# A change to a kernel

A Trainium2 kernel in raw Bass. Each change is traced through the code before it is run; then its result is given, and at the end why.

## The inputs

From the reference program:

~~~python
kernel_name = 'mk_prb_d1_jaxref_r8_8197c9'
_drawn_inputs = setup_inputs
def setup_inputs(seed: int=0):
    np.random.seed(seed)
    _w = jnp.asarray
    def _L0_attn_setup():
        import jax, jax.numpy as jnp
        import numpy as np
        D_MODEL = 256
        H = 16
        D_K = D_MODEL // H
        key = jax.random.key(seed)
        ks = jax.random.split(key, 9)
        b, n, d = (2, 256, D_MODEL)
        s = 1.0 / np.sqrt(d)
        return {'x': jax.random.normal(ks[0], (b, n, d), jnp.float32), 'Wq': jax.random.normal(ks[1], (d, d), jnp.float32) * s, 'bq': jax.random.normal(ks[2], (d,), jnp.float32) * 0.01, 'Wk': jax.random.normal(ks[3], (d, d), jnp.float32) * s, 'bk': jax.random.normal(ks[4], (d,), jnp.float32) * 0.01, 'Wv': jax.random.normal(ks[5], (d, d), jnp.float32) * s, 'bv': jax.random.normal(ks[6], (d,), jnp.float32) * 0.01, 'Wo': jax.random.normal(ks[7], (d, d), jnp.float32) * s, 'bo': jax.random.normal(ks[8], (d,), jnp.float32) * 0.01}
    _L0_attn_in = _L0_attn_setup()
    def _L0_ffn_setup():
        import jax, jax.numpy as jnp
        import numpy as np
        H = 256
        E = 16
        K = 4
        I = 176
        IS = 176 * 2
        B, S = (1, 128)
        key = jax.random.key(seed)
        ks = jax.random.split(key, 9)
        scale = 0.02
        return {'hidden_states': jax.random.normal(ks[0], (B, S, H), dtype=jnp.float32), 'gate_w': jax.random.normal(ks[1], (E, H), dtype=jnp.float32) * scale, 'w_gate': jax.random.normal(ks[2], (E, H, I), dtype=jnp.float32) * scale, 'w_up': jax.random.normal(ks[3], (E, H, I), dtype=jnp.float32) * scale, 'w_down': jax.random.normal(ks[4], (E, I, H), dtype=jnp.float32) * scale, 'sw_gate': jax.random.normal(ks[5], (H, IS), dtype=jnp.float32) * scale, 'sw_up': jax.random.normal(ks[6], (H, IS), dtype=jnp.float32) * scale, 'sw_down': jax.random.normal(ks[7], (IS, H), dtype=jnp.float32) * scale}
    _L0_ffn_in = _L0_ffn_setup()
    _d = {'L0_attn_x': _L0_attn_in['x'], 'L0_attn_Wq': _L0_attn_in['Wq'], 'L0_attn_bq': _L0_attn_in['bq'], 'L0_attn_Wk': _L0_attn_in['Wk'], 'L0_attn_bk': _L0_attn_in['bk'], 'L0_attn_Wv': _L0_attn_in['Wv'], 'L0_attn_bv': _L0_attn_in['bv'], 'L0_attn_Wo': _L0_attn_in['Wo'], 'L0_attn_bo': _L0_attn_in['bo'], 'L0_ffn_gate_w': _L0_ffn_in['gate_w'], 'L0_ffn_w_gate': _L0_ffn_in['w_gate'], 'L0_ffn_w_up': _L0_ffn_in['w_up'], 'L0_ffn_w_down': _L0_ffn_in['w_down'], 'L0_ffn_sw_gate': _L0_ffn_in['sw_gate'], 'L0_ffn_sw_up': _L0_ffn_in['sw_up'], 'L0_ffn_sw_down': _L0_ffn_in['sw_down']}
    _x0 = _d['L0_attn_x']
    _d['L0_attn_x'] = jax.random.normal(jax.random.fold_in(jax.random.key(seed), 1), (4, 1024, 256), dtype=_x0.dtype)
    del _x0
    return _d
def setup_inputs(seed=0):
    import zlib
    import numpy as np
    out = dict(_drawn_inputs(seed))
    spreads = {}
    factors = {'L0_attn_bq': 64.0,
     'L0_attn_bk': 64.0,
     'L0_attn_bv': 36.409,
     'L0_attn_bo': 39.848,
     'L0_ffn_gate_w': 8.0,
     'L0_ffn_w_gate': 8.0,
     'L0_ffn_w_up': 8.0,
     'L0_ffn_w_down': 7.998,
     'L0_ffn_sw_gate': 2.907,
     'L0_ffn_sw_up': 2.878,
     'L0_ffn_sw_down': 2.875,
     'L0_attn_Wq': 3.5,
     'L0_attn_Wk': 3.512,
     'L0_attn_Wv': 2.761}
    for name, (base, spread) in spreads.items():
        noise = np.random.default_rng([zlib.crc32(name.encode()), seed]).standard_normal(out[name].shape)
        drawn = base * np.exp(spread * noise) if base else spread * noise
        out[name] = jnp.asarray(drawn.astype(out[name].dtype))
    for name, factor in factors.items():
        out[name] = (out[name] * factor).astype(out[name].dtype)
    return out
~~~

## The kernel

This version passes the check below. Parts that the changes do not touch are left out, as marked.

~~~python
from contextlib import ExitStack
import concourse.bass as bass
from concourse import mybir
F32 = mybir.dt.float32
F16 = mybir.dt.float16
BF16 = mybir.dt.bfloat16
I32 = mybir.dt.int32
U32 = mybir.dt.uint32
ALU = mybir.AluOpType
ACT = mybir.ActivationFunctionType
AX = mybir.AxisListType
P = 128
XS = 64.0
WS = 256.0
# ... lines 15 to 23 left out
def token_mixer_with_experts(nc, x, wq, bq, wk, bk, wv, bv, wo, bo,
                             gate_w, w_gate, w_up, w_down, sw_gate, sw_up, sw_down, out):
    B, N, D = x.shape
    T = B * N
    E, _, I = w_gate.shape
    SH = sw_gate.shape[1] // I
    EW = E + SH
    H, DK = 16, D // 16
    TOPK = 4
    HC = D // P
    IP = I // 2
    TT = T // P
    CH = 512
    NCH = T // CH
    TPC = CH // P
    HG = H // 4
    NG = B * HG
    KT = N // P
    QC = N // CH
    UT = T * TOPK // P + E
# ... lines 44 to 59 left out
    with keep:
        def alloc(ctx):
            def sb(name, shape, dt=F32):
                return ctx.enter_context(nc.sbuf_tensor(name, shape, dt))
            def ps(name, shape, dt=F32):
                return ctx.enter_context(nc.psum_tensor(name, shape, dt))
            def sem(name):
                return ctx.enter_context(nc.semaphore(name))
            return sb, ps, sem
        sb, _, sem = alloc(keep)
        ident16 = sb("ident16", [P, P], F16)
        idh = sb("idh", [P, 2, P], BF16)
        ident = sb("ident", [P, P])
        gu_w = sb("gu_w", [P, EW, 2, HC, 2 * I], F16)
        dn_w = sb("dn_w", [IP, EW, 2, 2, D], F16)
# ... lines 75 to 84 left out
        qk_in = [sem(f"qk_in{i}") for i in range(NB)]
        v_in = [sem(f"v_in{i}") for i in range(NB)]
        s = Kernel()
        s.x, s.wq, s.bq, s.wk, s.bk, s.wv, s.bv, s.wo = x, wq, bq, wk, bk, wv, bv, wo
        s.bo, s.gate_w, s.w_gate, s.w_up, s.w_down, s.sw_gate, s.sw_up, s.sw_down = bo, gate_w, w_gate, w_up, w_down, sw_gate, sw_up, sw_down
        s.xf, s.out, s.xrow_d, s.xcol_d, s.q_d, s.k_d, s.v_d, s.slot_d = xf, out, xrow_d, xcol_d, q_d, k_d, v_d, slot_d
        s.rsum_d, s.alloc, s.ident16, s.idh, s.ident, s.gu_w, s.dn_w, s.woP = rsum_d, alloc, ident16, idh, ident, gu_w, dn_w, woP
        s.maskq, s.keepk, s.logits, s.entry, s.slot_i, s.tile_e, s.B, s.N = maskq, keepk, logits, entry, slot_i, tile_e, B, N
# ... lines 93 to 99 stand in the diff
        attention_and_experts(nc, s)
class Kernel:
# ... lines 102 to 114 left out
def prepare(nc, s):
    D, E, HC, H, DK, TT, TPC, CH, NCH = s.D, s.E, s.HC, s.H, s.DK, s.TT, s.TPC, s.CH, s.NCH
    I, IP, HG, SH = s.I, s.IP, s.HG, s.SH
    MO = D // P
    assert SH == 2 and NCH % 2 == 0 and NCH >= 6 and s.QC == 2 and s.HG == 2 * MO
    with ExitStack() as ctx:
        sb, ps, sem = s.alloc(ctx)
# ... lines 122 to 124 left out
        gT32 = sb("gT32", [P, HC, E])
        g16 = sb("g16", [P, 2, HC, E], F16)
        bqk = sb("bqk", [P, 2, MO])
        bvb = sb("bvb", [P, D])
        gu = sb("gu_stage", [P, SH, HC, 2, I])
        dn = sb("dn_stage", [IP, SH, 2, D])
        X = sb("X", [P, 2, TPC, D])
        XN = sb("XN", [P, TPC, D])
        XR = sb("XR", [P, 2, TPC, 2, D], F16)
        XT = sb("XT", [P, 2, TPC, 2, HC, P], F16)
        st6 = sb("st6", [P, TPC, 6])
        mv = sb("mv", [P, TPC, 2])
        rv = sb("rv", [P, TPC])
        re_ = sb("re_", [P, TPC])
# ... lines 139 to 144 stand in the diff
        Vg = V[:, :, :].rearrange("p (g j h) e -> p g j h e", g=HG, j=TPC)
        tp = [ps(f"tp{i}", [P, 2, 4 * P], F16) for i in range(2)]
        qk = [ps(f"qk{i}", [P, CH]) for i in range(2)]
        vp = [ps(f"vp{i}", [P, 2, D]) for i in range(2)]
        lg = ps("lg", [P, TPC, E])
        gt = ps("gt", [P, HC, E])
        const_set = sem("const_set"); const_made = sem("const_made"); wo_clear = sem("wo_clear"); wo_in = sem("wo_in")
        gu_in = [sem(f"gu_in{i}") for i in range(SH)]; hi_made = sem("hi_made"); lo_made = sem("lo_made")
        w_in = sem("w_in"); w_scaled = sem("w_scaled"); b_in = sem("b_in"); w_hi = sem("w_hi"); w_lo = sem("w_lo"); v_ones = sem("v_ones"); k_ones = sem("k_ones"); half_made = sem("half_made"); b_scaled = sem("b_scaled")
# ... lines 154 to 160 stand in the diff
        xr_st = [sem("xr_st0"), sem("xr_st1")]; xt_st = [sem("xt_st0"), sem("xt_st1")]; qk_st = [sem(f"qk_st{i}") for i in range(4)]; v_st = sem("v_st")
        block = ctx.enter_context(nc.Block())
# ... lines 163 to 165 left out
            return t.rearrange("p o c n -> p (o c) n")
        def expert_parts(e):
# ... lines 168 to 173 stand in the diff
        def _(sp):
            for i, w in enumerate((s.wq, s.wk, s.wv)):
                sp.dma_start(w32[:, i], w.rearrange("(c p) n -> p c n", p=P)).then_inc(w_in, 16)
            sp.dma_start(g32[:, :], s.gate_w).then_inc(b_in, 16)
            for i, b in enumerate((s.bq, s.bk)):
# ... lines 179 to 183 left out
            sp.dma_start(bvb[:, :], s.bv.rearrange("(a n) -> a n", a=1).broadcast_to([P, D])).then_inc(b_in, 16)
# ... lines 185 to 190 left out
            def store_rows(c):
                sp.wait_ge(xlo, TPC * (c + 1))
                sp.dma_start(s.xrow_d[c * CH:(c + 1) * CH, :].rearrange("(j p) d -> p j d", p=P),
                             XR[:, c % 2].rearrange("p j a d -> p j (a d)")).then_inc(xr_st[c % 2], 16)
            def step(c):
# ... lines 196 to 215 left out
            for p in range(2):
                sp.wait_ge(xr_st[p], 8 * NCH)
                sp.wait_ge(xt_st[p], 8 * NCH)
            for i in range(4):
                sp.wait_ge(qk_st[i], 16 * NCH)
            sp.wait_ge(v_st, 16 * NCH)
        @block.gpsimd
        def _(pool):
            def load_x(c):
                if c >= 2:
# ... lines 226 to 235 stand in the diff
                pool.memset(t[:, :], 0.0)
            for t in (s.idh, s.maskq):
                pool.memset(t[:, :, :], 0.0)
            last = pool.memset(s.keepk[:, :], 3.0e38)
            last.then_inc(const_set, 1)
            pool.wait_ge(const_set, 1)
            for t in (s.ident16, s.ident):
# ... lines 243 to 251 stand in the diff
                pool.memset(s.Vs[:, b, s.KT * s.VW:], 0.0)
            pool.wait_ge(const_made, 1)
            def halves(t, compare, fill, sign):
                for e in range(2):
                    part = t[64 * e:64 * e + 64]
                    pool.affine_select(out=part, in_=part, compare_op=compare, fill=fill, base=0,
# ... lines 258 to 262 left out
            halves(s.idh, ALU.not_equal, 1.0, 1)
            halves(s.maskq, ALU.is_ge, MASKED, 1)
# ... lines 265 to 281 stand in the diff
        @block.scalar
        def _(act):
            def root(c):
                act.wait_ge(rv_done, c + 1)
                act.activation(rstd[:, :], rv[:, :], ACT.Sqrt, scale=XS * XS).then_inc(rstd_done, 1)
            def rows_high(c):
                for j in range(TPC):
                    act.wait_ge(xn_done, TPC * c + j + 1)
                    if j == 0 and c >= 2:
                        act.wait_ge(xr_st[c % 2], 16 * (c // 2))
                    act.activation(XR[:, c % 2, j, 0], XN[:, j], ACT.Copy).then_inc(xhi, 1)
            def columns(c):
                for j in range(TPC):
                    if j % 2 == 0:
                        act.wait_ge(turned, TPC * c + j + 2)
                    if j == 0 and c >= 2:
                        act.wait_ge(xt_st[c % 2], 16 * (c // 2))
# ... lines 299 to 309 stand in the diff
                    act.wait_ge(f2_done, 4 * c + i - 1)
                bias = bqk[:, i // 2, i % MO:i % MO + 1]
                act.activation(F[:, i % 2], qk[i % 2][:, :], ACT.Identity, scale=QS / (XS * WS), bias=bias)
                if c:
                    act.wait_ge(qk_st[i], 16 * c)
# ... lines 315 to 323 stand in the diff
                               scale=1.0 / (XS * WS)).then_inc(lg_out, 1)
# ... lines 325 to 336 stand in the diff
                    to = F[:, i, h * D:(h + 1) * D].rearrange("p (g e r j) -> p e g r j", g=HG, e=2, j=2)
                    of = w32[:, i, h].rearrange("p (g j e r) -> p e g r j", g=HG, e=2, j=2)
                    for e in range(2):
                        act.activation(to[:, e], of[:, e], ACT.Copy, scale=WS).then_inc(w_scaled, 1)
            for i in range(2):
# ... lines 342 to 363 stand in the diff
                    dve.bn_stats(st6[:, j], X[:, c % 2, j]).then_inc(stats, 1)
                if c:
                    dve.wait_ge(xn_done, TPC * c)
                for j in range(TPC):
                    dve.wait_ge(stats, TPC * c + j + 1)
                    dve.bn_aggr(mv[:, j], st6[:, j]).then_inc(aggr, 1)
                dve.wait_ge(aggr, TPC * (c + 1))
                dve.tensor_scalar(re_[:, :], mv[:, :, 1], LN_EPS, None, ALU.add).then_inc(ve_done, 1)
# ... lines 372 to 382 stand in the diff
                    dve.tensor_scalar(XN[:, j], X[:, c % 2, j], mv[:, j, 0:1], rfin[:, j:j + 1],
                                      ALU.subtract, ALU.mult).then_inc(xn_done, 1)
            def rows_low(c):
                for j in range(TPC):
                    dve.wait_ge(xhi, TPC * c + j + 1)
                    dve.tensor_tensor(XR[:, c % 2, j, 1], XN[:, j], XR[:, c % 2, j, 0], ALU.subtract).then_inc(xlo, 1)
            def low_half(c, i):
                dve.wait_ge(f1_done, 4 * c + i + 1)
                dve.tensor_tensor(F2[:, i, 1], F[:, i % 2], F2[:, i, 0], ALU.subtract).then_inc(f2_done, 1)
            def values(c, i):
# ... lines 393 to 395 left out
                for g in range(HG):
                    gc = slice(4 * g * DK, 4 * (g + 1) * DK)
                    dve.scalar_tensor_tensor(
                        out=Vg[:, g, 2 * i:2 * i + 2, :, 0:DK],
# ... lines 400 to 433 stand in the diff
                dve.tensor_tensor(flat(w16[:, i, 1]), F[:, i], flat(w16[:, i, 0]), ALU.subtract).then_inc(w_lo, 1)
# ... lines 435 to 451 stand in the diff
        @block.tensor
        def _(pe):
            def turn(c):
                for j in range(TPC):
                    pe.wait_ge(xlo, TPC * c + j + 1)
                    if j == 0 and c:
                        pe.wait_ge(xt_done, TPC * c)
                    for a in range(2):
                        for h in range(HC):
                            o = (a * HC + h) * P
# ... lines 462 to 464 left out
            def step(c):
                p = c % 2
                pe.wait_ge(xt_done, TPC * (c + 1))
                for i in range(4):
# ... lines 469 to 472 left out
                    for a, b in PASSES:
                        for h in range(HC):
# ... lines 475 to 478 left out
                if later(c, 1) is not None:
# ... lines 480 to 485 stand in the diff
                        x = pe.matmul(lg[:, j], XT[:, p, j, a, h], g16[:, b, h], start=n == 0,
                                      stop=n == len(terms) - 1)
                x.then_inc(lg_done, 1)
                for i in range(2):
                    if c:
                        pe.wait_ge(v_out, 2 * HG * c)
                    for j in range(2):
                        n = 0
                        for a, b in PASSES:
                            for h in range(HC):
# ... lines 496 to 499 left out
            pe.wait_ge(const_made, 1)
            turn(0)
            pe.wait_ge(b_in, 16 * (2 * HG + 2))
# ... lines 503 to 509 stand in the diff
    TT, E, TOPK, UT, RS = s.TT, s.E, s.TOPK, s.UT, s.RS
    with ExitStack() as ctx:
        sb, ps, sem = s.alloc(ctx)
# ... lines 513 to 536 left out
        base = sb("base", [P, E])
# ... lines 538 to 555 left out
        const = sem("r_const"); step = sem("r_step"); expd = sem("r_exp"); mm = sem("r_mm")
        routed = sem("routed"); zeroed = sem("zeroed"); c0 = sem("r_c0")
# ... lines 558 to 561 left out
        def _(pool):
# ... lines 563 to 580 left out
        def _(sp):
# ... lines 582 to 585 left out
        def _(act):
# ... lines 587 to 589 left out
        def _(pe):
# ... lines 591 to 599 left out
        def _(dve):
            done = [0]
            def then(ins):
                done[0] += 1
                ins.then_inc(step, 1)
                dve.wait_ge(step, done[0])
# ... lines 606 to 664 left out
def attention_and_experts(nc, s):
    D, N, B, H, DK, HG, NG, KT, QC, CH, TT = s.D, s.N, s.B, s.H, s.DK, s.HG, s.NG, s.KT, s.QC, s.CH, s.TT
    STK, STM, VW = s.STK, s.STM, s.VW
    E, SH, I, IP, HC, UT, TOPK, T = s.E, s.SH, s.I, s.IP, s.HC, s.UT, s.TOPK, s.T
    Qs, Ks, Vs, qk_in, v_in = s.Qs, s.Ks, s.Vs, s.qk_in, s.v_in
    assert N == 2 * CH and HG == 4 and QC == 2
    with ExitStack() as ctx:
        sb, ps, sem = s.alloc(ctx)
        PB = 3
        probs = sb("probs", [P, PB, 4 * CH])
        part = sb("part", [P, 2, 2, 2, 2, KT])
# ... lines 676 to 682 left out
        YA = sb("YA", [P, KT, D])
        slots = sb("slots", [P, UT, 2], I32)
        GB, AHEAD = 8, 10
        XG = sb("XG", [P, GB, 2, HC, P], F16)
# ... lines 687 to 701 left out
        outs = ps("outs", [P, 2, D])
        mxp = smp[0:4 * KT, 0, 0:P]
        xp = turn[:, 0:2 * P].bitcast(F16)
        hp = turn[0:IP, 2 * P:4 * P]
        yp = outs[:, 0]
# ... lines 707 to 719 stand in the diff
        NV = TT * SH + UT
# ... lines 721 to 735 left out
        DIAG = [st for st, (q, t, _) in enumerate(STEPS) if t * P >= q * CH]
        SCP = []
        for st, (_, _, q0) in enumerate(STEPS):
            SCP += [(st, (0, 1))] if CH - q0 <= CH // 2 else [(st, (0,)), (st, (1,))]
        assert len(SCP) == SLOTS and MP == TURN
        LAST = [max(n for n, x in enumerate(SCP) if x[0] == st) for st in range(NST)]
        def values_at(n):
# ... lines 743 to 751 stand in the diff
            k = g % HG * SLOTS + n - PROJECT_FROM
# ... lines 753 to 763 left out
        def spread_units():
# ... lines 765 to 770 left out
            first, second, i, used = {}, {}, 0, 0
# ... lines 772 to 791 left out
        def adds_before_half(b, h):
            k = half_after(b, h)
            return 1 + k // 2 + 1 + sum(1 for x in HALF_AFTER if x < k)
        ALL_ADDS = (1 + UT // 2 + len(HALF_AFTER), UT // 2)
        a_const = sem("a_const")
        smax_done = sem("smax_done"); red_done = sem("red_done"); rmax_done = sem("rmax_done")
        mT_done = sem("mT_done"); nm_a = sem("nm_a"); nm_done = sem("nm_done"); nm_in = sem("nm_in")
        st_done = sem("st_done"); exp_done = sem("exp_done"); pv_done = sem("pv_done"); oe_done = sem("oe_done")
        sums_in = sem("sums_in"); rec_done = sem("rec_done"); rec_st = sem("rec_st"); rb_in = sem("rb_in")
        ot_done = sem("ot_done"); wo_done = sem("wo_done"); ya_done = sem("ya_done")
        scattered = sem("scattered"); sl_in = sem("sl_in")
        xg_in = [sem(f"xg_in{i}") for i in range(GB)]
# ... lines 804 to 810 stand in the diff
        out_st = [sem(f"out_st{i}") for i in range(YB)]
        block = ctx.enter_context(nc.Block())
        @block.gpsimd
        def _(pool):
            pool.memset(part[:, :, 1], -3.0e38).then_inc(a_const, 1)
            pool.memset(YA[:, 0], 0.0).then_inc(a_const, 1)
# ... lines 817 to 820 left out
            pool.dma_start(s.out[T:T + P, :], YA[:, 0]).then_inc(added[0], 16)
# ... lines 822 to 834 left out
            def scatter_add(r):
                pool.wait_ge(yo_done, ST + r + 1)
                if adds_before(r):
                    pool.wait_ge(added[r % 2], 16 * adds_before(r))
                pool.indirect_dma_start((s.out, s.acc_d)[r % 2], bass.IndirectOffsetOnAxis(ap=slots[:, r, 0:1], axis=0),
                                        Y[:, r % YB], None, compute_op=ALU.add).then_inc(added[r % 2], 16)
            def add_attention(b, h, adds):
                t0 = h * KT // 2
                pool.wait_ge(ya_done, b * KT + t0 + KT // 2)
                pool.wait_ge(added[0], 16 * adds)
# ... lines 845 to 851 stand in the diff
                pool.wait_ge(out_st[i], 16 * ST // YB)
            pool.wait_ge(cleared, 32)
# ... lines 854 to 863 left out
            for c in range(2):
                pool.wait_ge(added[c], 16 * ALL_ADDS[c])
            for b in range(B):
                pool.dma_start(s.out[b * N:(b + 1) * N, :], s.acc_d[b * N:(b + 1) * N, :],
                               accum_op=ALU.add, max_dma_last_dim=8192).then_inc(merged, 16)
# ... lines 869 to 871 left out
            pool.wait_ge(added[0], 16 * (ALL_ADDS[0] + 2))
        @block.sync
        def _(sp):
# ... lines 875 to 887 left out
            def spread_reciprocals(g):
                sp.wait_ge(rec_done, g + 1)
                sp.dma_start(s.rsum_d[g % 2].rearrange("h (p c) -> (h p) c", p=32), recs[:, :]).then_inc(rec_st, 16)
                sp.wait_ge(rec_st, 16 * (g + 1))
# ... lines 892 to 906 stand in the diff
                sp.dma_start(XC[:, t % 2].rearrange("p a c t -> p (a c t)"), s.xcol_d[t]).then_inc(xc_in[t % 2], 16)
            def late_columns(t):
                sp.wait_ge(xp_done, UT - GB + t - ST + 1)
                sp.dma_start(XG[:, t - ST].rearrange("p a c t -> p (a c t)"), s.xcol_d[t]).then_inc(late_in[t - ST], 16)
# ... lines 911 to 923 left out
            def after_second(v):
                if 0 < v <= SU and (v - 1) % SH == SH - 1:
                    t = (v - 1) // SH
# ... lines 927 to 930 left out
            sp.dma_start(s.acc_d.rearrange("(t p) d -> p t d", p=P),
                         YA[:, 0:1].broadcast_to([P, TT + 1, D])).then_inc(cleared, 16)
            sp.dma_start(s.out[ST * P:T, :], s.xf[ST * P:T, :]).then_inc(cleared, 16)
# ... lines 934 to 940 stand in the diff
                    if n == 0 and g + 2 < NG:
                        if g:
                            sp.wait_ge(st_done, SLOTS * g)
# ... lines 944 to 954 left out
                    if (g, n) in FIRST:
# ... lines 956 to 964 stand in the diff
        @block.tensor
        def _(pe):
            def masks(banks, col, mask, halves):
                for a, begin, end in halves:
                    for e in range(2):
                        rows = slice(64 * e, 64 * e + 64)
# ... lines 971 to 992 left out
            def turn_max(g):
                pe.wait_ge(rmax_done, g + 1)
                pe.transpose(mxp, rmax[:, g % 2, :], s.ident[:, :]).then_inc(mT_done, 1)
            def score_piece(g, n):
# ... lines 997 to 1002 left out
                if SLOTS * g + n:
                    pe.wait_ge(exp_done, SLOTS * g + n)
# ... lines 1005 to 1011 left out
            def values(g, st):
# ... lines 1013 to 1021 left out
                else:
                    pe.wait_ge(exp_done, SLOTS * g + LAST[st] + 1)
# ... lines 1024 to 1068 left out
            def load_expert(r):
                experts[r] = pe.value_load(s.tile_e[0:1, r:r + 1], min_val=0, max_val=E - 1)
            def expert_of(v):
                return experts[v - SU] if shared_of(v) is None else E + v % SH
            def gate_up(v):
# ... lines 1074 to 1076 left out
                if u is not None:
                    x = u // SH
                    if u % SH == 0:
# ... lines 1080 to 1082 left out
                            pe.wait_ge(late_in[x - ST], 16)
                    columns = XC[:, x % 2] if x < ST else XG[:, x - ST]
# ... lines 1085 to 1092 stand in the diff
                for a, b in PASSES:
                    for h in range(HC):
                        last = pe.matmul(gup[:, 0:2 * I], columns[:, a, h], weights_of(s.gu_w, e, b, h, slice(0, 2 * I)),
# ... lines 1096 to 1175 left out
        def _(dve):
# ... lines 1177 to 1187 left out
            def send_to_rows(g):
# ... lines 1189 to 1192 left out
                dve.scalar_tensor_tensor(out=nm[:, p, 1], in0=mxp, scalar=-1.0 / ONES, in1=nm[:, p, 0], op0=ALU.mult,
                                         op1=ALU.subtract).then_inc(nm_done, 1)
# ... lines 1195 to 1204 left out
            def normalise(g):
                b, hg = g // HG, g % HG
                dve.wait_ge(rb_in, 64 * (g + 1))
                if hg == 0 and b:
                    dve.wait_ge(wo_done, KT * b)
                for q in range(QC):
                    dve.tensor_tensor(OT[:, hg, q * CH:(q + 1) * CH], rb[:, q], oe[:, q], ALU.mult).then_inc(ot_done, 1)
# ... lines 1212 to 1217 left out
            def normalise_last(q):
                dve.wait_ge(spread, q + 1)
                dve.wait_ge(oe_done, QC * (NG - 1) + q + 1)
                dve.tensor_tensor(OT[:, HG - 1, q * CH:(q + 1) * CH], smp[:, q, :], oe[:, q], ALU.mult).then_inc(ot_done, 1)
            def silu_times_up(v):
                dve.wait_ge(th_done, v + 1)
                dve.scalar_tensor_tensor(out=sg[:, :], in0=th[:, :], scalar=1.0, in1=gup[:, 0:I],
                                         op0=ALU.add, op1=ALU.mult).then_inc(sg_done, 1)
# ... lines 1226 to 1228 left out
                dve.scalar_tensor_tensor(out=hf[:, v % FB], in0=sg[:, :], scalar=0.5 * HS / (XS * WS) ** 2,
                                         in1=gup[:, I:2 * I], op0=ALU.mult, op1=ALU.mult).then_inc(hf_done, 1)
            def low_part(v):
                dve.wait_ge(hh_done, v + 1)
                dve.tensor_tensor(h16[:, v % 2, 1].rearrange("i c t -> i (c t)"), hp,
                                  h16[:, v % 2, 0].rearrange("i c t -> i (c t)"), ALU.subtract).then_inc(hl_done, 1)
            def shared_out(t):
                if t >= ST:
                    dve.wait_ge(y_done, SH * (t + 1) + UT)
                    if (t - ST) % (KT // 2) == 0:
                        dve.wait_ge(added[0], 16 * (adds_before_half(B - 2, (t - ST) // (KT // 2)) + 1))
                    dve.tensor_scalar(YA[:, t - ST], yp, 1.0 / (HS * WS), None, ALU.mult).then_inc(yo_done, 1)
                    return
                dve.wait_ge(y_done, SH * (t + 1))
# ... lines 1243 to 1245 left out
                dve.scalar_tensor_tensor(out=Y[:, t % YB], in0=yp, scalar=1.0 / (HS * WS), in1=xs[:, t % 2],
                                         op0=ALU.mult, op1=ALU.add).then_inc(yo_done, 1)
            def attention_out(b, t):
                dve.wait_ge(wo_done, b * KT + t + 1)
                if b == B - 1:
                    with_shared(t, early)
                    return
# ... lines 1253 to 1259 stand in the diff
                dve.tensor_tensor(YA[:, t], bank, YA[:, t], ALU.add).then_inc(ya_done, 1)
            def mask_probs(g, st):
                w = CH - STEPS[st][2]
                block = probs[:, st % PB, 0:4 * w].rearrange("p (h w) -> p h w", h=4)[:, :, 0:P]
# ... lines 1264 to 1275 stand in the diff
                    shared_out(u // SH)
            dve.wait_ge(a_const, 1)
# ... lines 1278 to 1281 left out
            for g in range(NG):
                for n in range(SLOTS):
                    a, z = FIRST.get((g, n)), SECOND.get((g, n))
                    if a is not None and z is not None:
# ... lines 1286 to 1293 left out
                    if project_at(g, n) is not None:
# ... lines 1295 to 1298 left out
                    if a is not None:
                        silu_times_up(a)
# ... lines 1301 to 1309 stand in the diff
                        normalise(g - 1)
                    if n == OUT0:
# ... lines 1312 to 1326 left out
        def _(act):
            def exps(g, n):
                st, pairs = SCP[n]
                w = CH - STEPS[st][2]
                act.wait_ge(st_done, SLOTS * g + n + 1)
# ... lines 1332 to 1334 left out
                if len(pairs) == 2:
                    to = probs[:, st % PB, 0:4 * w].rearrange("p (j e w) -> p e j w", j=2, e=2)
                    of = stp[:, :, 0:2 * w].rearrange("p e (j w) -> p e j w", j=2)
                else:
                    j = pairs[0]
# ... lines 1340 to 1351 stand in the diff
                    act.wait_ge(sg_done, v)
                act.activation(th[:, :], gup[:, 0:I], ACT.Tanh, scale=0.5 / (XS * WS)).then_inc(th_done, 1)
            def high_part(v):
# ... lines 1355 to 1357 left out
                act.activation(h16[:, v % 2, 0].rearrange("i c t -> i (c t)"), hp, ACT.Copy).then_inc(hh_done, 1)
            def columns(r):
                act.wait_ge(xp_done, r + 1)
                act.wait_ge(gu_done, SU + r - 1)
                act.activation(XC[:, r % 2].rearrange("p a c t -> p (a c t)"), xp, ACT.Copy).then_inc(xc_done, 1)
# ... lines 1363 to 1366 left out
            def routed_out(r):
# ... lines 1368 to 1372 left out
                else:
                    act.wait_ge(added[r % 2], 16 * (adds_before(r - YB) + 1))
                weight = slots[:, :, :].bitcast(F32)[:, r, 1:2]
                act.activation(Y[:, r % YB], yp, ACT.Copy, scale=weight).then_inc(yo_done, 1)
            for g in range(NG):
                for n in range(SLOTS):
                    a, z = FIRST.get((g, n)), SECOND.get((g, n))
                    if a is not None and z is not None:
                        second_half(z)
                    exps(g, n)
                    if a is not None:
                        if SU <= a + 1 < SU + UT:
                            columns(a + 1 - SU)
# ... lines 1386 to 1394 stand in the diff
def kernel(**inputs):
# ... lines 1396 to 1411 left out
~~~

## The check

Each version is built for the chip and then run in the instruction-level simulator with its race detector on. The run must end, and the outputs must be finite and agree with the reference within bounds. A version can fail by a data race, a semaphore race, a deadlock, NaN or inf, wrong values, a read of memory that it has not written, or a refusal by the build. The simulator fills memory that was never written with NaN and refuses most reads of bytes that still belong to an earlier tile.

## Change 1, to the kernel above

~~~diff
--- before.py
+++ after.py
@@ -93,7 +93,6 @@
         s.D, s.T, s.E, s.I, s.SH, s.EW, s.H, s.DK = D, T, E, I, SH, EW, H, DK
         s.TOPK, s.HC, s.IP, s.TT, s.CH, s.NCH, s.TPC, s.HG = TOPK, HC, IP, TT, CH, NCH, TPC, HG
         s.NG, s.KT, s.QC, s.UT, s.RS, s.STK, s.STM = NG, KT, QC, UT, RS, STK, STM
-        s.EARLY = NCH - 1
         s.VW, s.Qs, s.Ks, s.Vs, s.qk_in, s.v_in, s.acc_d = VW, Qs, Ks, Vs, qk_in, v_in, acc_d
         prepare(nc, s)
         route(nc, s)
@@ -139,6 +138,7 @@
         rstd = sb("rstd", [P, TPC])
         nw = sb("nw", [P, 3, TPC])
         rfin = sb("rfin", [P, TPC])
+        spare = sb("spare", [P, 1])
         F = sb("F", [P, 2, CH])
         F2 = sb("F2", [P, 4, HALVES, CH], F16)
         V = sb("V", [P, HG * TPC * 4, DK + 1])
@@ -154,7 +154,7 @@
         gt_done = sem("gt_done"); gt_out = sem("gt_out")
         x_in = [sem("x_in0"), sem("x_in1")]
         stats = sem("stats"); aggr = sem("aggr"); ve_done = sem("ve_done"); rv_done = sem("rv_done")
-        rstd_done = sem("rstd_done"); nw_done = sem("nw_done"); xn_done = sem("xn_done"); xhi = sem("xhi"); xlo = sem("xlo")
+        rstd_done = sem("rstd_done"); nw_done = sem("nw_done"); rfin_done = sem("rfin_done"); xn_done = sem("xn_done"); xhi = sem("xhi"); xlo = sem("xlo")
         turned = sem("turned"); xt_done = sem("xt_done")
         qk_done = sem("qk_done"); f1_done = sem("f1_done"); f2_done = sem("f2_done"); v_done = sem("v_done"); v_out = sem("v_out")
         lg_done = sem("lg_done"); lg_out = sem("lg_out")
@@ -168,6 +168,9 @@
             e = slice(e, e + 1) if isinstance(e, int) else bass.ds(e, 1)
             return ([one(s.gu_w[:, e, a]).rearrange("p c (a i) -> p c a i", a=2) for a in range(2)],
                     [one(s.dn_w[:, e, a]) for a in range(2)])
+        SPLITS = [[E, E + 1]] + [[2 * c - 2, 2 * c - 1] for c in range(1, NCH - 2)] + [[10, 11, 12], [13, 14, 15]]
+        ORDER = [e for step in SPLITS for e in step]
+        assert sorted(ORDER) == list(range(E + SH))
         def later(c, ahead):
             return c + ahead if c + ahead < NCH else None
         @block.sync
@@ -226,10 +229,29 @@
                     pool.wait_ge(xn_done, TPC * (c - 1))
                 pool.dma_start(X[:, c % 2], s.xf[c * CH:(c + 1) * CH, :].rearrange("(j p) d -> p j d", p=P))\
                     .then_inc(x_in[c % 2], 16)
-            def load_expert(n, g, u, d):
+            def load_expert(k):
+                e, n = ORDER[k], k % 2
+                if k >= 2:
+                    pool.wait_ge(lo_made, 2 * (k - 1))
+                if e < E:
+                    g, u, d = s.w_gate[e], s.w_up[e], s.w_down[e]
+                else:
+                    c = slice((e - E) * I, (e - E + 1) * I)
+                    g, u, d = s.sw_gate[:, c], s.sw_up[:, c], s.sw_down[c, :]
                 pool.dma_start(gu[:, n, :, 0, :], g.rearrange("(c p) i -> p c i", p=P)).then_inc(gu_in[n], 16)
                 pool.dma_start(gu[:, n, :, 1, :], u.rearrange("(c p) i -> p c i", p=P)).then_inc(gu_in[n], 16)
                 pool.dma_start(dn[:, n], d.rearrange("(c p) n -> p c n", p=IP)).then_inc(gu_in[n], 16)
+            def newton(c):
+                def then(i, ins):
+                    ins.then_inc(nw_done, 1)
+                    pool.wait_ge(nw_done, 3 * c + i + 1)
+                pool.wait_ge(rstd_done, c + 1)
+                then(0, pool.tensor_tensor(nw[:, 0], rstd[:, :], rstd[:, :], ALU.mult))
+                then(1, pool.tensor_tensor(nw[:, 1], nw[:, 0], re_[:, :], ALU.mult))
+                then(2, pool.tensor_scalar(nw[:, 2], nw[:, 1], -0.5 / (XS * XS), 1.5, ALU.mult, ALU.add))
+                if c:
+                    pool.wait_ge(xn_done, TPC * c)
+                pool.tensor_tensor(rfin[:, :], rstd[:, :], nw[:, 2], ALU.mult).then_inc(rfin_done, 1)
             for c in range(2):
                 load_x(c)
             for t in (s.ident16, s.ident):
@@ -243,9 +265,9 @@
                 last = pool.affine_select(out=t[:, :], in_=t[:, :], compare_op=ALU.not_equal, fill=1.0, base=0,
                                           pattern=[[-1, P]], channel_multiplier=1)
             last.then_inc(const_made, 1)
-            for n in range(SH):
-                c = slice(n * I, (n + 1) * I)
-                load_expert(n, s.sw_gate[:, c], s.sw_up[:, c], s.sw_down[c, :])
+            for k in range(SH):
+                load_expert(k)
+            newton(0)
             pool.memset(V[:, :, DK:DK + 1], 1.0).then_inc(v_ones, 1)
             pool.memset(s.woP[:, :, :], 0.0).then_inc(wo_clear, 1)
             for b in range(NB):
@@ -265,17 +287,22 @@
             pool.affine_select(out=s.keepk[:, :], in_=s.keepk[:, :], compare_op=ALU.is_ge, fill=0.0, base=0,
                                pattern=[[1, P]], channel_multiplier=-1).then_inc(const_made, 1)
             pool.wait_ge(const_made, 2)
+            load_x(2)
+            newton(1)
+            load_x(3)
+            newton(2)
             def step(c):
+                if later(c, 2) is not None and c:
+                    newton(c + 2)
                 if c + 4 < NCH:
                     load_x(c + 4)
                 if c < 2 or c >= NCH - 2:
                     for b in range(c % 2, NB, 2):
                         pool.memset(s.Ks[:, b, 0 if c < 2 else 1], ONES).then_inc(k_ones, 1)
-                for e in (range(2) if c == 0 else (c + 1,) if c + 1 < s.EARLY else ()):
-                    pool.wait_ge(lo_made, 2 * (e + 1))
-                    load_expert(e % 2, s.w_gate[e], s.w_up[e], s.w_down[e])
-            for c in range(2, 4):
-                load_x(c)
+                first = sum(len(x) for x in SPLITS[:c])
+                for k in range(first, first + len(SPLITS[c])):
+                    if k + 2 < len(ORDER):
+                        load_expert(k + 2)
             for c in range(NCH):
                 step(c)
             pool.wait_ge(k_ones, 2 * NB)
@@ -299,11 +326,11 @@
                         act.wait_ge(v_done, 2 * (c - 1))
                     act.activation(XT[:, c % 2, j].rearrange("p a c t -> p (a c t)"), tp[j // 2][:, j % 2],
                                    ACT.Copy).then_inc(xt_done, 1)
-            def weights_high(e, n, loads):
-                (gh, _), (dh, _) = expert_parts(e)
-                act.wait_ge(gu_in[n], 48 * loads)
-                act.activation(gh, gu[:, n], ACT.Copy, scale=WS).then_inc(hi_made, 1)
-                act.activation(dh, dn[:, n], ACT.Copy, scale=WS).then_inc(hi_made, 1)
+            def weights_high(k):
+                (gh, _), (dh, _) = expert_parts(ORDER[k])
+                act.wait_ge(gu_in[k % 2], 48 * (k // 2 + 1))
+                act.activation(gh, gu[:, k % 2], ACT.Copy, scale=WS).then_inc(hi_made, 1)
+                act.activation(dh, dn[:, k % 2], ACT.Copy, scale=WS).then_inc(hi_made, 1)
             def product(c, i):
                 act.wait_ge(qk_done, 4 * c + i + 1)
                 if 4 * c + i >= 2:
@@ -315,9 +342,19 @@
                 act.activation(F2[:, i, 0], qk[i % 2][:, :], ACT.Identity, scale=QS / (XS * WS),
                                bias=bias).then_inc(f1_done, 1)
             def step(c):
-                for i in range(4):
-                    product(c, i)
-                if later(c, 2) is not None:
+                product(c, 0)
+                if c and later(c, 2) is not None:
+                    root(c + 2)
+                product(c, 1)
+                if c == 0:
+                    rows_high(1)
+                    act.wait_ge(gt_out, 1)
+                    act.activation(g16[:, 0], gT32[:, :, :], ACT.Copy, scale=WS).then_inc(w_hi, 1)
+                product(c, 2)
+                product(c, 3)
+                if c == 0:
+                    root(2)
+                elif later(c, 2) is not None:
                     rows_high(c + 2)
                 act.wait_ge(lg_done, c + 1)
                 act.activation(s.logits[:, c * TPC:(c + 1) * TPC, :], lg[:, :, :], ACT.Copy,
@@ -325,12 +362,13 @@
                 if later(c, 1) is not None:
                     columns(c + 1)
                 if c == 0:
-                    for n in range(SH):
-                        weights_high(E + n, n, 1)
-                else:
-                    weights_high(c - 1, (c - 1) % 2, (c - 1) // 2 + 2)
-                if later(c, 3) is not None:
-                    root(c + 3)
+                    rows_high(2)
+                first = sum(len(x) for x in SPLITS[:c])
+                for k in range(first, first + len(SPLITS[c])):
+                    weights_high(k)
+            act.wait_ge(const_set, 1)
+            act.activation(spare[:, :], s.ident[:, 0:1], ACT.Sqrt)
+            root(0)
             act.wait_ge(w_in, 48)
             for i in range(2):
                 for h in range(HC):
@@ -342,22 +380,14 @@
                 act.wait_ge(w_scaled, 2 * HC * (i + 1))
                 act.activation(flat(w16[:, i, 0]), F[:, i], ACT.Copy).then_inc(w_hi, 1)
             act.activation(w16[:, 2, 0], w32[:, 2], ACT.Copy, scale=WS).then_inc(w_hi, 1)
-            root(0)
             rows_high(0)
+            root(1)
             columns(0)
-            root(1)
-            rows_high(1)
-            act.wait_ge(gt_out, 1)
-            act.activation(g16[:, 0], gT32[:, :, :], ACT.Copy, scale=WS).then_inc(w_hi, 1)
-            root(2)
             act.wait_ge(b_scaled, 1)
             for c in range(NCH):
                 step(c)
         @block.vector
         def _(dve):
-            def newton(c, i, ins):
-                ins.then_inc(nw_done, 1)
-                dve.wait_ge(nw_done, 4 * c + i + 1)
             def variances(c):
                 dve.wait_ge(x_in[c % 2], 16 * (c // 2 + 1))
                 for j in range(TPC):
@@ -372,11 +402,7 @@
                 dve.wait_ge(ve_done, c + 1)
                 dve.reciprocal(rv[:, :], re_[:, :]).then_inc(rv_done, 1)
             def normalise(c):
-                dve.wait_ge(rstd_done, c + 1)
-                newton(c, 0, dve.tensor_tensor(nw[:, 0], rstd[:, :], rstd[:, :], ALU.mult))
-                newton(c, 1, dve.tensor_tensor(nw[:, 1], nw[:, 0], re_[:, :], ALU.mult))
-                newton(c, 2, dve.tensor_scalar(nw[:, 2], nw[:, 1], -0.5 / (XS * XS), 1.5, ALU.mult, ALU.add))
-                newton(c, 3, dve.tensor_tensor(rfin[:, :], rstd[:, :], nw[:, 2], ALU.mult))
+                dve.wait_ge(rfin_done, c + 1)
                 if c:
                     dve.wait_ge(xlo, TPC * c)
                 for j in range(TPC):
@@ -400,34 +426,43 @@
                         in0=vp[i][:, :, gc].rearrange("p j (h e) -> p j h e", h=4), scalar=1.0 / (XS * WS),
                         in1=bvb[:, gc].rearrange("p (j h e) -> p j h e", j=1, h=4).broadcast_to([P, 2, 4, DK]),
                         op0=ALU.mult, op1=ALU.add).then_inc(v_out, 1)
-            def weights_low(e, n, k):
-                (gh, gl), (dh, dl) = expert_parts(e)
+            def weights_low(k):
+                (gh, gl), (dh, dl) = expert_parts(ORDER[k])
                 dve.wait_ge(hi_made, 2 * k + 1)
-                dve.scalar_tensor_tensor(out=gl, in0=gu[:, n], scalar=WS, in1=gh,
+                dve.scalar_tensor_tensor(out=gl, in0=gu[:, k % 2], scalar=WS, in1=gh,
                                          op0=ALU.mult, op1=ALU.subtract).then_inc(lo_made, 1)
                 dve.wait_ge(hi_made, 2 * k + 2)
-                dve.scalar_tensor_tensor(out=dl, in0=dn[:, n], scalar=WS, in1=dh,
+                dve.scalar_tensor_tensor(out=dl, in0=dn[:, k % 2], scalar=WS, in1=dh,
                                          op0=ALU.mult, op1=ALU.subtract).then_inc(lo_made, 1)
             def step(c):
-                ahead = later(c, 2) is not None
                 low_half(c, 0)
-                if ahead:
+                if c and later(c, 2) is not None:
                     normalise(c + 2)
-                for i in range(1, 4):
-                    low_half(c, i)
-                if ahead:
+                low_half(c, 1)
+                if c == 0:
+                    rows_low(1)
+                    variances(2)
+                    dve.wait_ge(w_hi, 4)
+                    dve.scalar_tensor_tensor(out=g16[:, 1], in0=gT32[:, :, :], scalar=WS, in1=g16[:, 0],
+                                             op0=ALU.mult, op1=ALU.subtract).then_inc(w_lo, 1)
+                low_half(c, 2)
+                low_half(c, 3)
+                if c == 0:
+                    normalise(2)
+                elif later(c, 2) is not None:
                     rows_low(c + 2)
                 values(c, 0)
                 values(c, 1)
                 if c == 0:
-                    for n in range(SH):
-                        weights_low(E + n, n, n)
-                else:
-                    weights_low(c - 1, (c - 1) % 2, c + 1)
+                    rows_low(2)
                 if later(c, 3) is not None:
                     variances(c + 3)
+                first = sum(len(x) for x in SPLITS[:c])
+                for k in range(first, first + len(SPLITS[c])):
+                    weights_low(k)
             variances(0)
             normalise(0)
+            variances(1)
             rows_low(0)
             for i in range(2):
                 dve.wait_ge(w_hi, i + 1)
@@ -435,17 +470,11 @@
             dve.wait_ge(w_hi, 3)
             dve.scalar_tensor_tensor(out=w16[:, 2, 1], in0=w32[:, 2], scalar=WS, in1=w16[:, 2, 0],
                                      op0=ALU.mult, op1=ALU.subtract).then_inc(w_lo, 1)
-            variances(1)
             normalise(1)
-            rows_low(1)
             dve.wait_ge(gt_done, 1)
             dve.tensor_copy(gT32[:, :, :], gt[:, :, :]).then_inc(gt_out, 1)
-            dve.wait_ge(w_hi, 4)
-            dve.scalar_tensor_tensor(out=g16[:, 1], in0=gT32[:, :, :], scalar=WS, in1=g16[:, 0],
-                                     op0=ALU.mult, op1=ALU.subtract).then_inc(w_lo, 1)
             dve.wait_ge(b_in, 16 * (2 * HG + 2))
             dve.tensor_scalar(bqk[:, :, :], bqk[:, :, :], QS, None, ALU.mult).then_inc(b_scaled, 1)
-            variances(2)
             dve.wait_ge(v_ones, 1)
             for c in range(NCH):
                 step(c)
@@ -480,6 +509,8 @@
                     turn(c + 1)
                 if c:
                     pe.wait_ge(lg_out, c)
+                else:
+                    pe.wait_ge(w_lo, 4)
                 for j in range(TPC):
                     terms = [(a, b, h) for a in range(2) for b in range(2) for h in range(HC)]
                     for n, (a, b, h) in enumerate(terms):
@@ -503,7 +534,7 @@
             for c in range(HC):
                 last = pe.transpose(gt[:, c], g32[:, c * P:(c + 1) * P], s.ident[0:E, 0:E])
             last.then_inc(gt_done, 1)
-            pe.wait_ge(w_lo, 4)
+            pe.wait_ge(w_lo, 3)
             for c in range(NCH):
                 step(c)
 def route(nc, s):
@@ -707,13 +738,6 @@
         wop = outs[:, 1]
         early = smp[:, 1, 0:D]
         last_tiles = [stp[:, 0, 0:D], stp[:, 1, 0:D], gup[:, 0:D], turn[:, 0:D]]
-        stage = [XG[:, :, :, :, :].rearrange("p g a c t -> p (g a c t)").bitcast(F32),
-                 YA[:, :, :].rearrange("p t d -> p (t d)")]
-        GUW = HC * 2 * I
-        gu_stage = [t[:, 0:GUW].rearrange("p (c a i) -> p c a i", c=HC, a=2) for t in stage]
-        dn_stage = [t[0:IP, GUW:GUW + 2 * D].rearrange("p (c n) -> p c n", c=2) for t in stage]
-        WEIGHTS_FROM, WEIGHTS_STEP = 2, 5
-        LATER = E - s.EARLY
         SLOTS = 20
         ST = TT - KT
         SU = ST * SH
@@ -743,9 +767,6 @@
             return [st for st in range(NST) if LAST[st] + 1 == n]
         def shared_of(v):
             return v if v < SU else v - UT if v >= SU + UT else None
-        def weights_at(g, n, half):
-            k = g * SLOTS + n - WEIGHTS_FROM - 2 * half
-            return k // WEIGHTS_STEP if k >= 0 and k % WEIGHTS_STEP == 0 and k // WEIGHTS_STEP < LATER else None
         def outs_before(v):
             return v // SH if v <= SU else ST + min(v - SU, UT) + max(0, v - SU - UT) // SH
         def project_at(g, n):
@@ -804,7 +825,6 @@
         xc_in = [sem("xc_in0"), sem("xc_in1")]; xs_in = [sem("xs_in0"), sem("xs_in1")]
         sel_made = sem("sel_made"); floored = sem("floored"); inverted = sem("inverted"); spread = sem("spread")
         late_in = [sem(f"late_in{i}") for i in range(GB)]
-        we_in = [sem("we_in0"), sem("we_in1")]; whi_done = sem("whi_done"); wlo_done = sem("wlo_done")
         xp_done = sem("xp_done"); xc_done = sem("xc_done"); gu_done = sem("gu_done"); th_done = sem("th_done")
         sg_done = sem("sg_done"); hf_done = sem("hf_done"); hT_done = sem("hT_done"); hh_done = sem("hh_done"); hl_done = sem("hl_done")
         y_done = sem("y_done"); yo_done = sem("yo_done"); added = [sem("added0"), sem("added1")]; merged = sem("merged"); cleared = sem("cleared"); masked = sem("masked")
@@ -845,7 +865,6 @@
                 row = (b * KT + t0) * P
                 pool.dma_start(s.out[row:row + CH, :].rearrange("(t p) d -> p t d", p=P),
                                YA[:, t0:t0 + KT // 2], accum_op=ALU.add).then_inc(added[0], 16)
-            pool.wait_ge(wlo_done, 2 * LATER)
             for r in range(GB):
                 gather(r)
             for i in range(YB):
@@ -892,15 +911,6 @@
                 for h in range(4):
                     sp.dma_start(rb[32 * h:32 * h + 32].rearrange("p q c -> p (q c)"),
                                  s.rsum_d[g % 2, h:h + 1, :].broadcast_to([32, N])).then_inc(rb_in, 16)
-            def load_weights(e):
-                if e >= 2:
-                    sp.wait_ge(wlo_done, 2 * (e - 1))
-                elif e == 1:
-                    sp.wait_ge(added[0], 16)
-                    sp.wait_ge(cleared, 32)
-                for a, w in enumerate((s.w_gate, s.w_up)):
-                    sp.dma_start(gu_stage[e % 2][:, :, a, :], w[s.EARLY + e].rearrange("(c p) i -> p c i", p=P)).then_inc(we_in[e % 2], 16)
-                sp.dma_start(dn_stage[e % 2], s.w_down[s.EARLY + e].rearrange("(c p) n -> p c n", p=IP)).then_inc(we_in[e % 2], 16)
             def shared_columns(t):
                 if t >= 2:
                     sp.wait_ge(gu_done, SH * (t - 1))
@@ -934,7 +944,6 @@
             for t in range(2):
                 shared_columns(t)
                 shared_rows(t)
-            load_weights(0)
             send_max(0)
             for g in range(NG):
                 for n in range(SLOTS):
@@ -956,9 +965,6 @@
                         after_first(FIRST[g, n])
                     if (g, n) in SECOND:
                         after_second(SECOND[g, n])
-                    e = weights_at(g, n, 0)
-                    if e is not None and e + 1 < LATER:
-                        load_weights(e + 1)
             for i in range(YB):
                 sp.wait_ge(out_st[i], 16 * ST // YB)
             sp.wait_ge(cleared, 32)
@@ -1085,8 +1091,6 @@
                 else:
                     x = v - SU
                     pe.wait_ge(xc_done, x + 1)
-                    if x == 0:
-                        pe.wait_ge(wlo_done, 2 * LATER)
                     columns = XC[:, x % 2]
                 e = expert_of(v)
                 n = 0
@@ -1253,7 +1257,6 @@
                 if t % (KT // 2) == 0:
                     dve.wait_ge(added[0], 16 * (adds_before_half(b - 1, t // (KT // 2)) + 1 if b else 1))
                     dve.wait_ge(cleared, 32)
-                    dve.wait_ge(wlo_done, 2 * LATER)
                 dve.tensor_copy(YA[:, t], wop).then_inc(ya_done, 1)
             def with_shared(t, bank):
                 dve.wait_ge(yo_done, ST + UT + t + 1)
@@ -1264,12 +1267,6 @@
                 dve.wait_ge(exp_done, SLOTS * g + LAST[st] + 1)
                 dve.tensor_tensor(block, block, s.keepk[:, :].rearrange("p (h k) -> p h k", h=1).broadcast_to([P, 4, P]),
                                   ALU.min).then_inc(masked, 1)
-            def weights_low(e, part):
-                dve.wait_ge(whi_done, 2 * e + part + 1)
-                of, to = ((gu_stage[e % 2], s.gu_w[:, s.EARLY + e].rearrange("p b c (a i) -> p b c a i", a=2)),
-                          (dn_stage[e % 2], s.dn_w[:, s.EARLY + e]))[part]
-                dve.scalar_tensor_tensor(out=to[:, 1], in0=of, scalar=WS, in1=to[:, 0], op0=ALU.mult,
-                                         op1=ALU.subtract).then_inc(wlo_done, 1)
             def after_second(v):
                 u = shared_of(v - 1) if v else None
                 if u is not None and u % SH == SH - 1:
@@ -1301,9 +1298,6 @@
                     elif z is not None:
                         low_part(z)
                         after_second(z)
-                    for half in range(2):
-                        if weights_at(g, n - 1, half) is not None:
-                            weights_low(weights_at(g, n - 1, half), half)
                     if n == RECIPS and g:
                         reciprocals(g - 1)
                     if n == FINISH and g:
@@ -1340,12 +1334,6 @@
                     to = probs[:, st % PB, 2 * j * w:(2 * j + 2) * w].rearrange("p (e w) -> p e w", e=2)
                     of = stp[:, :, 0:w]
                 act.activation(to, of, ACT.Exp, scale=float(DK) ** -0.5 / QS ** 2).then_inc(exp_done, 1)
-            def weights_high(e, part):
-                if part == 0:
-                    act.wait_ge(we_in[e % 2], 48 * (e // 2 + 1))
-                of, to = ((gu_stage[e % 2], s.gu_w[:, s.EARLY + e].rearrange("p b c (a i) -> p b c a i", a=2)),
-                          (dn_stage[e % 2], s.dn_w[:, s.EARLY + e]))[part]
-                act.activation(to[:, 0], of, ACT.Copy, scale=WS).then_inc(whi_done, 1)
             def gates(v):
                 act.wait_ge(gu_done, v + 1)
                 if v:
@@ -1386,9 +1374,6 @@
                         gates(a)
                     elif z is not None:
                         second_half(z)
-                    for half in range(2):
-                        if weights_at(g, n, half) is not None:
-                            weights_high(weights_at(g, n, half), half)
 _INS = ["L0_attn_x", "L0_attn_Wq", "L0_attn_bq", "L0_attn_Wk", "L0_attn_bk", "L0_attn_Wv", "L0_attn_bv",
         "L0_attn_Wo", "L0_attn_bo", "L0_ffn_gate_w", "L0_ffn_w_gate", "L0_ffn_w_up", "L0_ffn_w_down",
         "L0_ffn_sw_gate", "L0_ffn_sw_up", "L0_ffn_sw_down"]
~~~

### Trace

**Step 1. Hunks in order.**
- `s.EARLY` is removed. All 18 experts now convert in `prepare`.
- `spare` [P,1] fp32 is added (4 bytes per partition), along with the semaphore `rfin_done`.
- `SPLITS` and `ORDER` index the experts.
- Pool: `load_expert(k)` uses `gu`, `dn`, `gu_in`, `lo_made`. `newton(c)` moves here from the vector engine and uses `rstd`, `nw`, `re_`, `rfin`. The order of `load_x` and `newton` is new.
- Scalar: `weights_high(k)`, a re-ordered `step`, a new opening `Sqrt` from `s.ident` into `spare`, and `root(0)` moved first.
- Vector: `newton` leaves, `weights_low(k)` arrives, and `variances`, `rows_low` and the `g16` low half are moved.
- Tensor: `w_lo` 4 becomes 3, with 4 required before the first `lg`.
- Attention: `stage`, `load_weights`, `weights_high`, `weights_low`, `we_in`, `whi_done`, `wlo_done` and their waits go.

**Step 2. SPLITS.** T = 4096, CH = 512, NCH = 8, E = 16, SH = 2. The list is [16,17], then c = 1..5 gives [0,1] up to [8,9], then [10,11,12] and [13,14,15]. That makes 8 steps and 18 entries, and the sorted list equals range(18), so the assert holds.

**Step 3. Stage slots.** Does `load_expert(k)` overwrite `gu[:, k % 2]` too early? It waits for `lo_made >= 2*(k-1)`. `weights_low(k-2)` brings the count to 2(k-2)+2 = 2(k-1).
- k = 2 waits for 2.
- k = 14 waits for 26, which `weights_low(12)` gives.
- k = 17 waits for 32, which `weights_low(15)` gives.

`weights_low(k)` waits for `hi_made` 2k+1 and 2k+2, so the scalar reads are over as well. The `gu_in` wait is 48*(k//2+1), three DMAs of 16 each, with one load per slot in flight. Step 6 loads k = 14, 15, 16 while the scalar and vector engines walk 12, 13, 14 in the same order, so there is no cycle. These waits close it.

**Step 4. newton on Pool.** Operands: `rstd`, `re_`, `nw`, `rfin` are all SBUF, so they are legal there. Can `root(1)` overwrite `rstd` while `newton(0)` reads it? `root(1)` waits for `rv_done` 2. That comes from `variances(1)`, which has `dve.wait_ge(xn_done, TPC * c)` = 4 before `bn_aggr`. `normalise(0)` supplies that after `rfin_done` 1, which the last reader of `rstd` increments. The same chain covers `re_`, `rv`, `mv` and the `nw` columns. `rfin` is rewritten only after `pool.wait_ge(xn_done, TPC * c)`. The three inner results each have `nw_done` 3c+i+1 waited for. Ordered.

**Step 5. Deadlock over the opening.**
- Pool: `newton(0)` needs `root(0)`, now early on the scalar queue, which needs `variances(0)`, first on the vector queue.
- `load_x(2)` needs `xn_done` 4.
- `newton(1)` needs `root(1)`, which follows `rows_high(0)`.
- `load_x(3)` needs `xn_done` 8, from `normalise(1)` before the vector `step(0)`.
- `newton(2)` needs `root(2)`, after `product(0,3)`. That product needs `f2_done` 2 from `low_half(0,0)` and `low_half(0,1)`, which are issued before the vector engine reaches `normalise(2)`.
- `variances(2)` precedes it and needs `load_x(2)`, which Pool issued before blocking.
- `dve.wait_ge(w_hi, 4)` needs the scalar `g16` copy after `product(0,1)` and `rows_high(1)`, both reachable.
- Tensor `turn(1)` needs `xlo` 8 from `rows_low(1)`, which now sits in vector `step(0)` and needs only `rows_high(1)`. The `w_lo` 4 wait before `lg` is met there too.

No loop appears.

**Step 6. Middle and last trips.** Step 3: `newton(5)`, then `load_x(7)` waits for `xn_done` 24 from `normalise(5)`, which follows `low_half(3,0)`; `root(5)` follows `product(3,0)`. Step 5 does `newton(7)`; steps 6 and 7 have no `later(c, 2)`. The counts agree. `XN` is rewritten behind `xlo` TPC*c, and `rows_low(c+1)` always comes before `normalise(c+2)` in the vector order, `rows_low(1)` and `rows_low(2)` included.

**Step 7. The new opening on the scalar engine.** The lines are
`act.wait_ge(const_set, 1)` and
`act.activation(spare[:, :], s.ident[:, 0:1], ACT.Sqrt)`.
Who writes `s.ident`, and when? Pool issues `pool.memset(t[:, :], 0.0)` for `ident16` and `ident`, then the others, then `last = pool.memset(s.keepk[:, :], 3.0e38)` with `last.then_inc(const_set, 1)`. So the bytes have been written by the time the read starts, and NaN is not the problem.

Is the memset the last write? No. Directly after `pool.wait_ge(const_set, 1)` comes `for t in (s.ident16, s.ident):` with `pool.affine_select(out=t[:, :], in_=t[:, :], ...)`, whose final call increments `const_made`. That writes the whole of `s.ident`, column 0 included.

Does anything put the scalar read before or after this write? `const_set` reaches 1 and releases both engines together. Pool waits for nothing from the scalar engine before the `affine_select`. The scalar engine does not wait for `const_made`, and the activation carries no increment for Pool to wait on. The Trainium skill's architecture overview says engines run in parallel and synchronize only through semaphores, and that unsynchronized access to the same memory is a hazard. The read of `ident[:, 0:1]` and the in-place write of `ident` are therefore unordered on every schedule. That `spare` is never read makes the value harmless, yet the two accesses still conflict.

**Step 8. Could an unseen line order them?** The scalar block is printed from its start to `root(0)` apart from function bodies, and the Pool lines between `const_set` and the `affine_select` of `ident` stand in the diff. No room is left for a hidden wait.

**Step 9. Attention side.** The removed `wlo_done` waits guarded `XG` and `YA` as stages and the late weights. The stages are gone, and `gu_w` and `dn_w` are complete when `prepare` ends. `attention_out` keeps its waits on `added[0]` and `cleared`. No printed line still names `EARLY`, `LATER`, `weights_at` or `wlo_done`. Nothing is left hanging.

**Step 10. Weighing.** Slots, counts, the moved `newton` and the queue orders hold. The one fault is the warm-up `Sqrt` reading `s.ident` after `const_set`, while Pool's `affine_select` rewrites it before `const_made`. It is met at the very start, independent of timing, and the race detector is expected to report it.

Verdict before the run: it fails with a data race (chance of passing: 6 in 100).

### Result

The version failed with a data race.

~~~text
RaceCondition: Single-core race (core 0)
WRITE(ident) without proper synchronization with prior op READ(ident) which is Activation instruction #1, but this WRITE is only synchronized with Activation instructions through #0.
Prior Instruction I-408 : ACT Activation wait:S[const_set]>=1 out=[dt.float32@spare_set:[[1, 128], [1, 1]]] in=[dt.float32@ident_set:[[128, 128], [1, 1]], 0, 1, 0] func=ActivationFunctionType.Sqrt 
Current Instruction I-218 :  PL TensorScalarAffineSelect out=[dt.float32@ident_set:[[128, 128], [1, 128]]] in=[R[Pool_val_1065353216_219], dt.float32@ident_set:[[128, 128], [1, 128]]] base=0 pattern=[[-1, 128]] channel_multiplier=1 compare_op=AluOpType.not_equal fill_value=nan  update:S[const_made]++1
~~~

## Trying a fix

Step 7 names this fault: READ(ident) is I-408, the warm-up Sqrt released by const_set>=1; WRITE(ident) is Pool's affine_select I-218, which increments const_made. The read needs that increment. Waiting for it keeps the early Sqrt; the tensor queue's printed const_made wait is already right.

~~~diff
--- before.py
+++ after.py
@@ -367,5 +367,5 @@
                 for k in range(first, first + len(SPLITS[c])):
                     weights_high(k)
-            act.wait_ge(const_set, 1)
+            act.wait_ge(const_made, 1)
             act.activation(spare[:, :], s.ident[:, 0:1], ACT.Sqrt)
             root(0)
~~~

The first const_made increment comes from the last write of ident, so the Sqrt reads finished zeros and ones. Pool waits for nothing from the scalar queue before that increment, so no cycle is added. The second increment follows Pool's own wait for the first, so the count is safe. No space is added. The remaining risk is a second fault in the reordered opening or in left-out lines; the recounted printed chains hold. Chance of passing: 88 in 100.

The patched version passed the check.

The pass confirms that waiting for the first `const_made` increment removes the reported race and that the reordered opening ends with correct values; the patched version was not run on a chip. The patch cures the fault. The scalar queue, `root(0)` included, now waits until Pool's `affine_select` calls on `ident16` and `ident` are done. A separate one-column tensor, set before `const_set` and not rewritten, would be another source for the read.

## Why change 1 failed

The rule, from the Trainium skill's architecture overview, is that engines run in parallel and only a semaphore orders them. Before the change the printed scalar code of `prepare` did not read `s.ident`, and the tensor queue waited for `const_made` before its first transpose.

A chip would likely not be harmed. No printed line reads `spare`, the read cannot disturb the write, and column 0 holds only 0 or 1 either way, so the outputs stay the same. This is not run.

The trace in hindsight. Step 7 decided it, and it holds. Step 8 rightly closed the chance of a hidden wait, since the deciding lines are all printed, some in the kernel listing and some in the diff. It only misplaces two lines: `pool.wait_ge(const_set, 1)` and the `for t in (s.ident16, s.ident):` after it stand in the kernel listing.

The recounted figures hold: 18 entries in 8 steps, `lo_made` 2, 26 and 32 for k = 2, 14 and 17, loads 14, 15, 16 in step 6, `xn_done` 24 for `load_x(7)`, and `f2_done` 2 for `product(0,3)`.

The patched version keeps the moved `newton`, the new `load_expert` order and the removed attention waits. Its pass agrees with what steps 3 to 6 and 9 concluded, in the simulator only. Step 10 named no second fault, and the run showed none.

To carry over. When an added warm-up instruction borrows an existing constant as its input, check that the read is ordered against every write of that buffer. A wait for an earlier memset does not order the read against a later write. For a later write, the read can wait for that write's increment, or the write can wait for an increment of the read.
